# A change to a kernel

A Trainium2 kernel in raw Bass. Each change is traced through the code before it is run; then its result is given, and at the end why.

## The inputs

From the reference program:

~~~python
kernel_name = 'mk_gps_d2_gnn_r16_7c58ec'
~~~

The reference program's inputs, by name, type and shape:

~~~text
x: float32 [6250, 256]
src: int32 [100000]
dst: int32 [100000]
edge_weight: float32 [100000]
L0_gnn_w1: float32 [256, 256]
L0_gnn_gamma1: float32 [256]
L0_gnn_beta1: float32 [256]
L0_gnn_w2: float32 [256, 256]
L0_gnn_eps_weight: float32 [1]
L0_gnn_gamma_h: float32 [256]
L0_gnn_beta_h: float32 [256]
L0_mix_Wq: float32 [4, 256, 256]
L0_mix_Wk: float32 [4, 256, 256]
L0_mix_Wv: float32 [4, 256, 256]
L0_mix_Wo: float32 [4, 256, 256]
L0_mix_bo: float32 [4, 256]
L0_mix_ln1_g: float32 [4, 256]
L0_mix_ln1_b: float32 [4, 256]
L0_mix_W1: float32 [4, 256, 1024]
L0_mix_b1: float32 [4, 1024]
L0_mix_W2: float32 [4, 1024, 256]
L0_mix_b2: float32 [4, 256]
L0_mix_ln2_g: float32 [4, 256]
L0_mix_ln2_b: float32 [4, 256]
L0_ffn_router_w: float32 [8, 256]
L0_ffn_w1: float32 [8, 256, 256]
L0_ffn_b1: float32 [8, 256]
L0_ffn_w2: float32 [8, 256, 256]
L0_ffn_b2: float32 [8, 256]
L1_gnn_W_layer: float32 [256, 256]
L1_gnn_b_layer: float32 [256]
L1_gnn_w_a1: float32 [1, 256]
L1_gnn_b_a1: float32 [1]
L1_gnn_w_a2: float32 [1, 256]
L1_gnn_b_a2: float32 [1]
L1_mix_ln1_g: float32 [256]
L1_mix_ln1_b: float32 [256]
L1_mix_Wx: float32 [256, 256]
L1_mix_bx: float32 [256]
L1_mix_Wq: float32 [32, 4]
L1_mix_Wk: float32 [32, 4]
L1_mix_Wv: float32 [32, 32]
L1_mix_Wo: float32 [256, 256]
L1_mix_bo: float32 [256]
L1_mix_ln2_g: float32 [256]
L1_mix_ln2_b: float32 [256]
L1_mix_W1: float32 [256, 1024]
L1_mix_b1: float32 [1024]
L1_mix_W2: float32 [1024, 256]
L1_mix_b2: float32 [256]
L1_ffn_attention_mask: float32 [8, 1, 1, 256]
L1_ffn_wr: float32 [256, 1]
L1_ffn_br: float32 [1]
L1_ffn_w1: float32 [256, 1024]
L1_ffn_b1: float32 [1024]
L1_ffn_w2: float32 [1024, 256]
L1_ffn_b2: float32 [256]
~~~

## The kernel

This version passes the check below. Parts that the changes do not touch are left out, as marked.

~~~python
from contextlib import ExitStack, contextmanager
import numpy as np
import concourse.bass as bass
from concourse import mybir
F32 = mybir.dt.float32
I32 = mybir.dt.int32
BF16 = mybir.dt.bfloat16
ALU = mybir.AluOpType
ACT = mybir.ActivationFunctionType
AX_X = mybir.AxisListType.X
ds = bass.ds
P = 128
N = 6250
D = 256
# ... lines 15 to 18 left out
NCH = N // CW
# ... lines 20 to 29 left out
class Phase:
# ... lines 31 to 36 left out
    def sb(self, name, shape, dt=F32):
        return self.ctx.enter_context(self.nc.sbuf_tensor(f"{self.name}_{name}", shape, dt))
    def ps(self, name, shape, dt=F32):
        return self.ctx.enter_context(self.nc.psum_tensor(f"{self.name}_{name}", shape, dt))
    def sem(self, name):
        s = self.nc.alloc_semaphore(f"{self.name}_{name}")
        self.sems.append(s)
        return s
# ... lines 45 to 114 left out
HB = NODES // P
PB = 4
NB = 110
# ... lines 118 to 122 left out
class Edges:
    def __init__(self, nc, scratch, keep, sums, orders, table_d):
        def sb(ctx, name, shape, dt=F32):
            return ctx.enter_context(nc.sbuf_tensor(f"edges_{name}", shape, dt))
        self.nc, self.orders, self.table_d = nc, orders, table_d
        self.place = [None, sb(keep, "place1", [P, ET], I32)]
        self.record = [None, sb(keep, "record1", [P, ET, 3])]
        self.acc, self.bucket = sb(sums, "acc", [P, HB, D + 1]), sb(scratch, "bucket", [1, NPR], I32)
        self.rec, self.idx = sb(scratch, "rec", [P, ST, 3]), sb(scratch, "idx", [P, ST], I32)
        self.one = [sb(scratch, f"one{b}", [P, 2 * PB, P]) for b in range(2)]
# ... lines 133 to 140 left out
        sem = lambda name: nc.alloc_semaphore(f"edges_{name}")
# ... lines 142 to 144 left out
        self.landed = [sem(f"landed{q}") for q in range(GR)]
        self.scaled, self.onehot, self.summed, self.added = (sem(n) for n in ("scaled", "onehot", "summed", "added"))
    def dve_rank(self, dve, v):
        vec, mask, run = self.nc.vector, self.mask, self.run
# ... lines 149 to 166 left out
    def dve_place(self, dve):
        vec, rank_i = self.nc.vector, self.place[1]
# ... lines 169 to 220 left out
    def dve_select(self, dve, n):
# ... lines 222 to 225 left out
        T8 = 2 * PB
        self.nc.vector.tensor_tensor(self.one[n % 2][:, :, :], self.iota_t[:, None, :].to_broadcast([P, T8, P]),
                                     self.rec[:, n * T8:(n + 1) * T8, 0:1].to_broadcast([P, T8, P]), ALU.is_equal).then_inc(self.onehot, 1)
    def dve_add(self, dve, u, s_ps):
        h = dve.value_load(self.bucket[0:1, u:u + 1], min_val=0, max_val=HB - 1)
        dve.wait_ge(self.summed, u + 1)
        if u:
            dve.wait_ge(self.added, u)
        self.nc.vector.tensor_tensor(self.acc[:, ds(h, 1), :], self.acc[:, ds(h, 1), :], s_ps[u % 2][:, None, 0:D + 1], ALU.add).then_inc(self.added, 1)
# ... lines 235 to 242 left out
    def pe_sum(self, pe, u, s_ps):
        n, k = u // PB, u % PB
        if k == 0:
            pe.wait_ge(self.onehot, n + 1)
            pe.wait_ge(self.scaled, n + 1)
        if u >= 2:
            pe.wait_ge(self.added, u - 1)
        for t in range(2):
            mm = self.nc.tensor.matmul(s_ps[u % 2][:, 0:D + 1], self.one[n % 2][:, 2 * k + t, :], self.g[n % GR][:, 2 * k + t, :], start=(t == 0), stop=(t == 1))
        mm.then_inc(self.summed, 1)
def open_stage(nc, name, x_d, table_d, keys, weights, orders, edges, c_d):
    S = range(2)
    with Phase(nc, name) as ph:
# ... lines 256 to 262 left out
        ident, eps_t = ph.sb("ident", [P, P]), ph.sb("eps", [P, 1])
# ... lines 264 to 272 left out
        above, less = ([ph.sb(f"{n}{s}", [P, w]) for s in S] for n, w in (("above", HB + 1), ("less", HB)))
# ... lines 274 to 281 left out
        split, counted, summed, laid = ([ph.sem(f"{n}{s}") for s in S] for n in ("split", "counted", "summed", "laid"))
        masked, scanned, picked, placed, signed = ph.sem("masked"), ph.sem("scanned"), ph.sem("picked"), ph.sem("placed"), ph.sem("signed")
# ... lines 284 to 492 left out
    def __init__(self, nc, ph, x, ident, turned_ps, gain, offset, eps=1e-5, by_exp=False, depth=2, read=None):
        self.depth, self.read = depth, read
        self.nc, self.x, self.ident, self.ps, self.gain, self.offset, self.by_exp, self.eps = nc, x, ident, turned_ps, gain, offset, by_exp, eps
# ... lines 496 to 555 left out
def attend_rows(nc, name, span, edges, first, x_d, qT_d, mixer, c_d, gain_d, offset_d, wq_d, wk_d, wv_d, wo_d, bo_d):
    KH, KP, R, scale = 2, P, 32, 32 ** -0.25
    NQ = D // R
    with SpanPhase(nc, name, span) as ph:
        x = [ph.sb(f"x{b}", [TT, 2, D]) for b in range(2)]
        ident, blocks, eighth, bo, diag = ph.sb("ident", [P, P]), ph.sb("blocks", [KP, KH, P]), ph.sb("eighth", [P, P]), ph.sb("bo", [P, 2]), ph.sb("diag", [P, 2, P])
# ... lines 562 to 565 left out
        kmax, run, nbias, fade, ksum = ([ph.sb(f"{n}{b}", [KP, KH]) for b in range(2)] for n in ("kmax", "run", "nbias", "fade", "ksum"))
# ... lines 567 to 573 left out
        s_ps = [ph.ps(f"s_ps{k}", [P, 512]) for k in range(2)]
# ... lines 575 to 679 left out
        def _(act):
# ... lines 681 to 686 left out
            for c in range(NCH):
# ... lines 688 to 697 left out
                last.then_inc(faded, 1)
# ... lines 699 to 702 left out
                nc.scalar.activation(qe[b][:], qs[b][:], ACT.Exp, scale=scale).then_inc(q_exp, 1)
                if c + 2 < NCH:
                    ln.act_root(act, c + 2, b)
                if c:
                    act.wait_ge(qT_made, c - 1 + NOW)
                    act.wait_ge(q_saved[1 - b], (c - 1) // 2 * 16 + 16)
                    nc.scalar.activation(qT[1 - b][:, :, :], qTps, ACT.Copy).then_inc(qT_copied, 1)
                act.wait_ge(ekT_made, c + NOW)
                act.wait_ge(sum_made, c + OLD)
                nc.scalar.activation(ekT[b][:, :, :], ekps, ACT.Copy).then_inc(ekT_copied, 1)
# ... lines 713 to 716 left out
            nc.scalar.activation(qT[(NCH - 1) % 2][:, :, :], qTps, ACT.Copy).then_inc(qT_copied, 1)
# ... lines 718 to 723 left out
            nc.scalar.activation(mixer[:, :, :], ekT_ps[:, :].rearrange("p (h e) -> p h e", h=2), ACT.Copy).then_inc(kept, 1)
            act.wait_ge(kept, 1)
        @block.vector
        def _(dve):
# ... lines 728 to 740 left out
            def added(c, k):
# ... lines 742 to 750 left out
            for c in range(NCH):
# ... lines 752 to 754 left out
                nc.vector.tensor_reduce(kmax[b][:, :], kps, AX_X, ALU.max).then_inc(k_maxed, 1)
                dve.wait_ge(k_maxed, c + NOW)
                dve.wait_ge(k_run, c + PREV)
                dve.wait_ge(faded, c + PREV)
# ... lines 759 to 761 left out
                nc.vector.tensor_scalar(nbias[b][:, :], run[b][:, :], -scale, None, ALU.mult).then_inc(k_bias, 1)
# ... lines 763 to 765 left out
                nc.vector.tensor_reduce(qmax[b][:, :], qps, AX_X, ALU.max).then_inc(q_maxed, 1)
                dve.wait_ge(q_maxed, c + NOW)
                dve.wait_ge(q_exp, c + OLD)
                nc.vector.tensor_tensor(qs[b][:], qps, qmax[b][:, :].unsqueeze(2).to_broadcast([TT, 2 * NQ, R]), ALU.subtract).then_inc(q_less, 1)
# ... lines 770 to 777 left out
                nc.vector.tensor_reduce(qsum[b][:, :], qe[b][:], AX_X, ALU.add).then_inc(q_summed, 1)
# ... lines 779 to 783 left out
                nc.vector.tensor_tensor(qn[b][:], qe[b][:], qrec[b][:, :].unsqueeze(2).to_broadcast([TT, 2 * NQ, R]), ALU.mult).then_inc(q_normed, 1)
                added(c, 2)
                dve.wait_ge(faded, c + NOW)
# ... lines 787 to 800 left out
            nc.vector.tensor_tensor(sumt[:, :, :], sumt[:, :, :], rtotal[:, :].unsqueeze(2).to_broadcast([KP, KH, D]), ALU.mult).then_inc(ended, 1)
            dve.wait_ge(folded, 1)
            nc.vector.tensor_tensor(ctxT[:, :, :], k_ps[:, 0:KH * P].rearrange("p (h d) -> p h d", h=KH), blocks[:, :, :], ALU.mult).then_inc(masked, 1)
def forward_rows(nc, name, span, edges, first, rank, KH, KP, x_d, qT_d, mixer, out_d, c_d, gain_d, offset_d, w1_d, b1_d, w2_d, b2_d):
    F = 4 * D
    FG = F // P
    with (SpanPhase(nc, name, span) if span else Phase(nc, name)) as ph:
# ... lines 808 to 813 left out
        ident, ones, diag, b2row = ph.sb("ident", [P, P]), ph.sb("ones", [P, TT]), ph.sb("diag", [P, 2, P]), ph.sb("b2row", [TT, D])
# ... lines 815 to 817 left out
        s_ps = [ph.ps(f"s_ps{k}", [P, 512]) for k in range(2)]
# ... lines 819 to 830 left out
        def _(sp):
            for b in range(2):
                sp.sem_inc(saved[b], 16)
            def load(c, b):
                sp.dma_start(q[b][:, :, :], qT_d[:, :, ds(c * CW, CW)]).then_inc(loaded[b], 16)
# ... lines 836 to 915 left out
        def _(dve):
# ... lines 917 to 924 left out
            def plus_bias(c, b):
                dve.wait_ge(y_added, c + OLD)
                nc.vector.tensor_tensor(xb[b][:, :, :], x[b][:, :, :], b2row[:, None, :].to_broadcast([TT, 2, D]), ALU.add).then_inc(b2_added, 1)
            def added(c, k):
# ... lines 929 to 964 left out
def attend_low(nc, name, span, x_d, qT_d, mixer, c_d, gain_d, offset_d, wx_d, bx_d, wq_d, wk_d, wv_d, wo_d, bo_d):
    KP, R, NQ = 32, 4, 8
    with SpanPhase(nc, name, span) as ph:
        x = [ph.sb(f"x{b}", [TT, 2, D]) for b in range(3)]
        ident, blocks, eighth, diag = ph.sb("ident", [P, P]), ph.sb("blocks", [KP, D]), ph.sb("eighth", [P, KP]), ph.sb("diag", [P, 2, P])
# ... lines 970 to 975 left out
        kmax, run, nbias, fade, ksum = ([ph.sb(f"{n}{b}", [KP, 1]) for b in range(2)] for n in ("kmax", "run", "nbias", "fade", "ksum"))
# ... lines 977 to 986 left out
        (k_made, q_made, ekT_made, sum_made, qT_made, k_maxed, k_run, k_bias, q_plus, q_maxed, q_less, q_exp, q_summed, q_rec, q_normed, k_exp, faded,
         ekT_copied, qT_copied, sum_added, total_added) = (ph.loop_sem(n) for n in (
             "k_made", "q_made", "ekT_made", "sum_made", "qT_made", "k_maxed", "k_run", "k_bias", "q_plus", "q_maxed", "q_less", "q_exp", "q_summed",
             "q_rec", "q_normed", "k_exp", "faded", "ekT_copied", "qT_copied", "sum_added", "total_added"))
        started, ended, turned, scaled, fed_made, fed_plus, ctx_made, masked, ctx_turned, ctx_copied, mixed, kept = (ph.sem(n) for n in (
            "started", "ended", "turned", "scaled", "fed_made", "fed_plus", "ctx_made", "masked", "ctx_turned", "ctx_copied", "mixed", "kept"))
        ln = RowNorm(nc, ph, x, ident, turn_ps, gain, offset, by_exp=True, depth=3, read=sum_made)
# ... lines 994 to 1000 left out
        def _(sp):
# ... lines 1002 to 1008 left out
            def save(c):
                sp.wait_ge(qT_copied, c + NOW)
                sp.dma_start(qT_d[:, :, ds(c * CW, CW)], qT[c % 2][:, :, :]).then_inc(q_saved[c % 2], 16)
# ... lines 1012 to 1096 left out
        def _(act):
# ... lines 1098 to 1101 left out
            nc.scalar.activation(wxT[:, :, :], k_ps[:, :].rearrange("p (k f) -> p k f", k=2), ACT.Copy).then_inc(prepared, 1)
            act.wait_ge(prep, 2)
            nc.scalar.activation(fold[:, :, :], q_ps[:, 0:2 * P].rearrange("p (i j) -> p i j", i=2)[:, :, 0:2 * KP], ACT.Copy).then_inc(folded, 1)
            nc.scalar.activation(bq[:, :], q_ps[0:TT, 2 * P:2 * P + KP], ACT.Copy).then_inc(folded, 1)
# ... lines 1106 to 1108 left out
            for c in range(NCH):
# ... lines 1110 to 1113 left out
                nc.scalar.activation(ek[b][:, :], kps, ACT.Exp, bias=nbias[b][:, 0:1], accum_out=ksum[b][:, 0:1]).then_inc(k_exp, 1)
                act.wait_ge(sum_added, c + OLD)
                nc.scalar.activation(fade[b][:, :], run[1 - b][:, :], ACT.Exp, bias=nbias[b][:, 0:1]).then_inc(faded, 1)
# ... lines 1117 to 1120 left out
                nc.scalar.activation(qe[b][:], qs[b][:], ACT.Exp).then_inc(q_exp, 1)
                if c + 2 < NCH:
                    ln.act_root(act, c + 2, b)
                if c:
                    act.wait_ge(qT_made, c - 1 + NOW)
                    act.wait_ge(q_saved[1 - b], (c - 1) // 2 * 16 + 16)
                    nc.scalar.activation(qT[1 - b][:, 0, :], qTps, ACT.Copy).then_inc(qT_copied, 1)
                act.wait_ge(ekT_made, c + NOW)
                act.wait_ge(sum_made, c + OLD)
                nc.scalar.activation(ekT[b][:, :, :], ekps, ACT.Copy).then_inc(ekT_copied, 1)
            act.wait_ge(qT_made, NCH - 1 + NOW)
            act.wait_ge(q_saved[(NCH - 1) % 2], (NCH - 1) // 2 * 16 + 16)
            nc.scalar.activation(qT[(NCH - 1) % 2][:, 0, :], qTps, ACT.Copy).then_inc(qT_copied, 1)
            act.wait_ge(turned, 1)
            for k in range(2):
                last = nc.scalar.activation(means[:, k, :], k_ps[:, k * P:k * P + KP], ACT.Identity, bias=offset[:, k:k + 1], scale=gain[:, k:k + 1])
# ... lines 1137 to 1142 left out
            nc.scalar.activation(ctxT[:, :, :], k_ps[:, 0:2 * P].rearrange("p (k d) -> p k d", k=2)[:, :, 0:KP], ACT.Copy).then_inc(ctx_copied, 1)
            act.wait_ge(mixed, 1)
            nc.scalar.activation(mixer[0:KP, 0, :], ekT_ps[0:KP, 0:D], ACT.Copy).then_inc(kept, 1)
            act.wait_ge(kept, 1)
        @block.vector
        def _(dve):
# ... lines 1149 to 1167 left out
            def sums_added(c, b):
                dve.wait_ge(sum_made, c + NOW)
                dve.wait_ge(sum_added, c + PREV)
                nc.vector.scalar_tensor_tensor(sumt[:, :], sumt[:, :], fade[b][:, 0:1], sums, ALU.mult, ALU.add).then_inc(sum_added, 1)
            dve.wait_ge(started, 7)
            dve.wait_ge(folded, 2)
            for c in range(NCH):
# ... lines 1175 to 1177 left out
                nc.vector.tensor_reduce(kmax[b][:, :], kps, AX_X, ALU.max).then_inc(k_maxed, 1)
                dve.wait_ge(k_maxed, c + NOW)
                dve.wait_ge(k_run, c + PREV)
                dve.wait_ge(faded, c + PREV)
# ... lines 1182 to 1187 left out
                nc.vector.tensor_tensor(qb[b][:].rearrange("p (t g) r -> p t (g r)", t=2), q_ps[0:TT, 0:2 * KP].rearrange("p (t j) -> p t j", t=2),
                                        bq[:, None, :].to_broadcast([TT, 2, KP]), ALU.add).then_inc(q_plus, 1)
                dve.wait_ge(q_plus, c + NOW)
                nc.vector.tensor_reduce(qmax[b][:, :], qb[b][:], AX_X, ALU.max).then_inc(q_maxed, 1)
# ... lines 1192 to 1196 left out
                nc.vector.tensor_tensor(qs[b][:], qb[b][:], qmax[b][:, :].unsqueeze(2).to_broadcast([TT, 2 * NQ, R]), ALU.subtract).then_inc(q_less, 1)
# ... lines 1198 to 1201 left out
                nc.vector.tensor_reduce(qsum[b][:, :], qe[b][:], AX_X, ALU.add).then_inc(q_summed, 1)
# ... lines 1203 to 1205 left out
                dve.wait_ge(faded, c + NOW)
                dve.wait_ge(total_added, c + PREV)
                nc.vector.scalar_tensor_tensor(total[:, :], total[:, :], fade[b][:, 0:1], ksum[b][:, :], ALU.mult, ALU.add).then_inc(total_added, 1)
                dve.wait_ge(q_rec, c + NOW)
                dve.wait_ge(qT_made, c + OLD)
                nc.vector.tensor_tensor(qn[b][:], qe[b][:], qrec[b][:, :].unsqueeze(2).to_broadcast([TT, 2 * NQ, R]), ALU.mult).then_inc(q_normed, 1)
# ... lines 1212 to 1223 left out
GR = 5
EARLY_ROWS = 13
def bucket_rows(nc, sp, order, rec, bucket, loaded):
    sp.dma_start(rec[:, 0:ST, :], order[0].rearrange("(p t) c -> p t c", p=P)).then_inc(loaded, 16)
# ... lines 1228 to 1234 stand in the diff
            return ctx.enter_context(nc.sbuf_tensor(f"messages_{name}", shape, dt))
        self.nc, self.order, self.table_d = nc, order, table_d
        self.acc, self.ident, self.bucket = sb("acc", [P, HB, D + 1], ctx=held), sb("ident", [P, P], ctx=held), sb("bucket", [1, NPR], I32)
# ... lines 1238 to 1244 stand in the diff
        self.heldT = [sb(f"heldT{b}", [P, T8, P], BF16) for b in range(2)]
        self.stays, self.a1_c, self.look = sb("stays", [P, NPR]), sb("a1_c", [P, NPR]), sb("look", [P, NPR, LOOK], BF16)
# ... lines 1247 to 1266 stand in the diff
        pool.dma_start(self.bucket[0:1, :], order[1].rearrange("(o u) -> o u", o=1)).then_inc(self.loaded, 16)
        pool.wait_ge(self.loaded, 32)
        nc.gpsimd.tensor_copy(self.idx[:, :], self.rec[:, :, 1]).then_inc(self.ready, 1)
# ... lines 1270 to 1281 stand in the diff
        if n == 0:
            dve.wait_ge(self.ready, 2)
        if n >= ONES:
# ... lines 1285 to 1301 stand in the diff
        vec, b = self.nc.vector, n % 2
        now, new = slice(n * PB, (n + 1) * PB), slice(n * PB + 1, (n + 1) * PB + 1)
        dve.wait_ge(self.peaked, 2 * n + 2)
        if n:
            dve.wait_ge(self.raw, n)
        vec.tensor_tensor_scan(self.best[:, new], self.stays[:, now], self.peak[b][:, :], self.best[:, n * PB:n * PB + 1], ALU.mult, ALU.max).then_inc(self.chained, 1)
# ... lines 1308 to 1310 left out
        vec.tensor_tensor(self.mraw[b][:, :], self.best[:, new], self.a1_c[:, now], ALU.add).then_inc(self.raw, 1)
# ... lines 1312 to 1314 left out
        vec.scalar_tensor_tensor(self.m32[b][:, :], self.mraw[b][:, :], 0.01, self.mraw[b][:, :], ALU.mult, ALU.max).then_inc(self.maxed, 1)
        dve.wait_ge(self.maxed, n + 1)
        vec.tensor_copy(self.look[:, now, 3], self.m32[b][:, :]).then_inc(self.m_hi, 1)
        dve.wait_ge(self.m_hi, n + 1)
        vec.tensor_tensor(self.look[:, now, 4], self.m32[b][:, :], self.look[:, now, 3], ALU.subtract).then_inc(self.m_mid, 1)
        dve.wait_ge(self.m_mid, n + 1)
        vec.tensor_tensor(self.m[:, new], self.look[:, now, 3], self.look[:, now, 4], ALU.add).then_inc(self.m_sum, 1)
        dve.wait_ge(self.m_sum, n + 1)
        if n >= 2:
            dve.wait_ge(self.fallen, n - 1)
        vec.tensor_tensor(self.drop[b][:, :], self.m[:, now], self.m[:, new], ALU.subtract).then_inc(self.dropped, 1)
    def dve_exponents(self, dve, n):
# ... lines 1327 to 1340 stand in the diff
        if n >= 2:
            dve.wait_ge(self.exped, n - 1)
        vec.tensor_tensor(self.d[b][:, :], self.lz[b][:, :], self.found[b][:, :, 1], ALU.subtract).then_inc(self.less, 1)
    def dve_weight(self, dve, n):
        if not 0 <= n < NB:
            return
# ... lines 1347 to 1353 stand in the diff
        u = n * PB + k
        h = dve.value_load(self.bucket[0:1, u:u + 1], min_val=0, max_val=HB - 1)
        if k == 0:
            dve.wait_ge(self.faded, n + 1)
# ... lines 1358 to 1364 stand in the diff
            return
        act.wait_ge(self.onehot, n + 1)
        act.wait_ge(self.shifted, n + 1)
        if n:
            act.wait_ge(self.hturned, 2 * n)
        for j in range(T8):
            ins = self.nc.scalar.activation(self.held[:, j, :], self.one[n % ONES][:, j, :], ACT.Copy, scale=self.a2s[n % 2][:, j:j + 1])
        ins.then_inc(self.held_s, 1)
    def act_sign(self, act, n, k):
        if not 0 <= n < NB:
            return
# ... lines 1376 to 1382 stand in the diff
        b = n % 2
        act.wait_ge(self.dropped, n + 1)
        if n >= 2:
# ... lines 1386 to 1417 stand in the diff
        mm.then_inc(self.looked, 1)
    def pe_sum(self, pe, n, k):
        if not 0 <= n < NB:
# ... lines 1421 to 1430 stand in the diff
        ones = ph.sb("ones", [1, P])
        a1_rows, a2_rows, a1_t = ph.sb("a1_rows", [HB, P]), ph.sb("a2_rows", [NT, TT]), ph.sb("a1_t", [P, NPR])
        bucket_row, bucket_f, is_bucket = ph.sb("bucket_row", [P, NPR], I32), ph.sb("bucket_f", [P, NPR]), ph.sb("is_bucket", [HB, NPR])
        rest, low, least, number, spare = ph.sb("rest", [P, NPR]), ph.sb("low", [NT, 1]), ph.sb("least", [1, 1]), ph.sb("number", [P, 1]), ph.sb("spare", [P, P])
        p_ps, t_ps = ph.ps("p_ps", [P, 512]), ph.ps("t_ps", [P, 512])
        loaded, edge0, pre, found0 = (ph.sem(n) for n in ("loaded", "edge0", "pre", "found0"))
        ident, iota_t, look, shift, stays = ms.ident, ms.iota_t, ms.look, ms.shift, ms.stays
# ... lines 1438 to 1440 left out
        def _(sp):
            sp.wait_ge(edge0, 1)
            for to, src in ((iota_t[:, :], c_d["iota"]), (ident[:, :], c_d["ident"]), (a1_rows[0:HB - 1, :], scores_d[1, 0:FULL].rearrange("(h l) -> h l", l=P)),
                            (a1_rows[HB - 1:HB, 0:N - FULL], scores_d[1, FULL:N].rearrange("(o l) -> o l", o=1)),
                            (a2_rows[:, :], scores_d[0].rearrange("(t p) -> t p", p=TT)), (bucket_row[:, :], ms.order[1].partition_broadcast(P))):
# ... lines 1446 to 1460 left out
        def _(dve):
            nc.vector.memset(a1_rows[:, :], 0.0).then_inc(edge0, 1)
            nc.vector.memset(ones[:, :], 1.0).then_inc(edge0, 1)
            nc.vector.memset(ms.best[:, 0:1], 0.0).then_inc(edge0, 1)
            nc.vector.memset(ms.m[:, 0:1], 0.0).then_inc(edge0, 1)
            nc.vector.memset(stays[:, 0:1], 0.0).then_inc(edge0, 1)
            nc.vector.memset(look[:, :, 5:6], 0.0).then_inc(edge0, 1)
            nc.vector.memset(ms.acc[:, :, :], 0.0).then_inc(edge0, 1)
# ... lines 1469 to 1472 left out
            step(nc.vector.tensor_reduce(low[:, :], a2_rows[:, :], AX_X, ALU.min))
            dve.wait_ge(found0, 1)
            step(nc.vector.tensor_reduce(least[:, :], p_ps[0:1, 0:NT], AX_X, ALU.min))
            step(nc.vector.tensor_tensor_reduce(spare[:, :], ident[:, :], iota_t[:, :], 1.0, 0.0, ALU.mult, ALU.add, number[:, :]))
            dve.wait_ge(found0, 2)
            step(nc.vector.tensor_scalar(shift[:, 0:1], p_ps[:, 64:65], -1.0, 1.0, ALU.mult, ALU.add))
            step(nc.vector.tensor_scalar(shift[:, 1:2], p_ps[:, 64:65], -1.0, None, ALU.add))
# ... lines 1480 to 1485 left out
            step(nc.vector.tensor_scalar(ms.a1_c[:, :], a1_t[:, :], shift[:, 1:2], None, ALU.add))
            step(nc.vector.tensor_copy(look[:, :, 0], a1_t[:, :]))
            dve.wait_ge(pre, 11)
            step(nc.vector.tensor_tensor(rest[:, :], a1_t[:, :], look[:, :, 0], ALU.subtract))
            dve.wait_ge(pre, 12)
            step(nc.vector.tensor_copy(look[:, :, 1], rest[:, :]))
            dve.wait_ge(pre, 13)
            step(nc.vector.tensor_tensor(look[:, :, 2], rest[:, :], look[:, :, 1], ALU.subtract))
            dve.wait_ge(pre, 14)
            dve.wait_ge(edge0, 7)
def forward_messages(nc, name, span, ms, KH, KP, x_d, qT_d, mixer, out_d, c_d, gain_d, offset_d, w1_d, b1_d, w2_d, b2_d):
    F = 4 * D
    FG = F // P
    STEPS = 4
    with SpanPhase(nc, name, span) as ph:
# ... lines 1501 to 1505 left out
        ident, ones, diag, b2row = ms.ident, ph.sb("ones", [P, TT]), ph.sb("diag", [P, 2, P]), ph.sb("b2row", [TT, D])
        gain, offset, b2, b1 = ph.sb("gain", [P, 2]), ph.sb("offset", [P, 2]), ph.sb("b2", [P, 2]), ph.sb("b1", [P, FG])
        w1, w2 = ph.sb("w1", [P, 2, F]), ph.sb("w2", [P, FG, D])
        a_ps, y_ps = ph.ps("a_ps", [P, 512]), ph.ps("y_ps", [P, 512])
        f_ps = [ph.ps(f"f_ps{i}", [P, 512]) for i in range(2)]
        ms.banks(ph)
# ... lines 1512 to 1522 left out
        def _(sp):
            def load(c, b):
                sp.dma_start(q[b][:, :, :], qT_d[:, :, ds(c * CW, CW)]).then_inc(loaded[b], 16)
# ... lines 1526 to 1539 left out
        def _(pe):
# ... lines 1541 to 1546 left out
                    for k in range(KH):
                        mm = nc.tensor.matmul(aps[:, t, :], q[b][:, k, t * TT:(t + 1) * TT], mixer[0:KP, k, :], start=(k == 0), stop=(k == KH - 1))
                mm.then_inc(a_made, 1)
# ... lines 1550 to 1562 stand in the diff
                mm = nc.tensor.matmul(y_ps[0:TT, k * P:(k + 1) * P], ones[:, :], diag[:, k, :], start=True, stop=True)
            mm.then_inc(b2_made, 1)
            pe.wait_ge(weights, 16 * len(loads))
# ... lines 1566 to 1568 left out
            for c in range(NCH):
                b, s = c % 2, STEPS * c - 2
# ... lines 1571 to 1596 left out
                step(s + 2, next_attention, lambda: lower_part(0, 0))
                step(s + 3, lambda: lower_part(0, 1), lambda: lower_part(1, 0))
                if c + 1 < NCH:
# ... lines 1600 to 1606 stand in the diff
            act.preload_act_table_set("natural_log_exp_and_others")
            act.wait_ge(ln.eps_ready, 1)
            act.wait_ge(weights, 16 * len(loads))
            ln.act_root(act, 0, 0)
            ln.act_affine(act, 0, 0, up_done)
            def step(s, first, second, reload=False):
                ms.act_sign(act, s + 1, 0)
                first()
                ms.act_sign(act, s + 1, 1)
                ms.act_held(act, s + 2)
                second()
                if reload:
# ... lines 1619 to 1624 stand in the diff
                    if m == 0 and c:
                        act.wait_ge(y_made, c + PREV)
                    act.wait_ge(up, 4 * c + m + 1)
# ... lines 1628 to 1635 left out
                        ln.act_affine(act, c + 1, 1 - b, up_done)
                step(s, lambda: curve(0), lambda: curve(1), reload=True)
                step(s + 1, lambda: curve(2), lambda: curve(3), reload=True)
# ... lines 1639 to 1645 stand in the diff
            def attention(c, b):
                dve.wait_ge(loaded[b], c // 2 * 32 + 32)
                dve.wait_ge(a_made, c + NOW)
# ... lines 1649 to 1653 left out
            def plus_bias(c, b):
                dve.wait_ge(y_added, c + OLD)
                if c >= 2:
                    dve.wait_ge(saved[b], c // 2 * 16)
                nc.vector.tensor_tensor(y[b][:, :, :], x[b][:, :, :], b2row[:, None, :].to_broadcast([TT, 2, D]), ALU.add).then_inc(b2_added, 1)
            def step(s, first, second):
# ... lines 1660 to 1674 stand in the diff
            dve.wait_ge(weights, 16 * len(loads))
            for k in range(2):
                nc.vector.tensor_scalar(diag[:, k, :], ident[:, :], b2[:, k:k + 1], None, ALU.mult).then_inc(prep, 1)
# ... lines 1678 to 1682 left out
            for c in range(NCH):
                b, s = c % 2, STEPS * c - 2
# ... lines 1685 to 1699 left out
                    nc.vector.tensor_tensor(y[c % 2][:, :, :], yps, y[c % 2][:, :, :], ALU.add).then_inc(y_added, 1)
                step(s, last_output, lambda: None)
                step(s + 1, lambda: None, lambda: None)
# ... lines 1703 to 1709 stand in the diff
    def __init__(self, ph, x_d, xn_d, mix_d, c_d, router_d, w1_d, w2_d, b1_d, b2_d):
        NE, E2 = 8, self.SHOWN
        self.x = [ph.sb(f"x{b}", [P, 2, CW]) for b in range(3)]
        self.xn, self.mix = ([ph.sb(f"{n}{b}", [TT, 2, D]) for b in range(3)] for n in ("xn", "mix"))
        self.ident, self.router, self.before = ph.sb("ident", [P, P]), ph.sb("router", [P, 2, NE]), ph.sb("before", [TT, NE, NE])
# ... lines 1715 to 1731 left out
def message_layer(nc, name, ahead, edges, xn_d, u_d, norm_d, factors, c_d, eps_d, w1_d, w2_d, g1_d, o1_d, g2_d, o2_d, spread):
# ... lines 1733 to 1742 left out
    with Phase(nc, name) as ph:
        acc = edges.acc
        ident, w1, w2, epsw, eps_t = ph.sb("ident", [P, P]), ph.sb("w1", [P, 2, D]), ph.sb("w2", [P, 2, D]), ph.sb("epsw", [P, 1]), ph.sb("eps", [P, 1])
# ... lines 1746 to 1753 left out
        o_ps, m_ps = ([ph.ps(f"{n}{b}", [P, 512]) for b in range(3)] for n in ("o_ps", "m_ps"))
        d_ps = ph.ps("d_ps", [P, 512])
# ... lines 1756 to 1828 left out
        def _(act):
# ... lines 1830 to 1834 left out
            def keep_y(g):
                act.wait_ge(turned, g + 1)
                after(act, z_made, g - 2)
                nc.scalar.activation(y[g % 3][:, :, 0:width[g]], o_ps[g % 3][:, :].rearrange("p (k c) -> p k c", k=2)[:, :, 0:width[g]],
                                     ACT.Copy).then_inc(y_kept, 1)
            keep_y(0)
            for g in range(NG):
# ... lines 1842 to 1844 left out
                nc.scalar.activation(z[:, :, g * GW:g * GW + width[g]], m_ps[g % 3][:, :].rearrange("p (h c) -> p h c", h=2)[:, :, 0:width[g]],
                                     ACT.Copy).then_inc(z_kept, 1)
# ... lines 1847 to 1851 left out
            for c in range(NCH):
                after(act, u_made, c - 2)
                for h in range(2):
                    ins = nc.scalar.activation(y[c % 3][:, h, 0:CW], z[:, h, c * CW:(c + 1) * CW], ACT.Relu, bias=shift1[:, h:h + 1], scale=scale1[:, h:h + 1])
# ... lines 1856 to 1858 left out
        def _(dve):
            def join(g):
# ... lines 1861 to 1863 left out
                nc.vector.scalar_tensor_tensor(yr[g % 3][0:lanes, 0:tiles, :], xn[g % 3][0:lanes, 0:tiles, :], epsw[0:lanes, 0:1],
                                               acc[0:lanes, 2 * g:2 * g + tiles, 0:D], ALU.mult, ALU.add).then_inc(joined, 1)
# ... lines 1866 to 1869 left out
            def factors_of(k, statted, gain, offset, scale, shift):
# ... lines 1871 to 1878 left out
                nc.vector.tensor_tensor(scale, inv[:, :], gain[:, :], ALU.mult).then_inc(sem, 1)
                dve.wait_ge(sem, 3)
                nc.vector.tensor_tensor(t[:, :], mv[:, :, 0], scale, ALU.mult).then_inc(sem, 1)
                dve.wait_ge(sem, 4)
                nc.vector.tensor_tensor(shift, offset[:, :], t[:, :], ALU.subtract).then_inc(sem, 1)
                dve.wait_ge(sem, 5)
            nc.vector.memset(eps_t[:, :], 1e-5).then_inc(eps_set, 1)
            nc.vector.tensor_scalar(deg[:, :], acc[:, :, D], 1.0, None, ALU.max).then_inc(counted, 1)
# ... lines 1887 to 1898 left out
            for c in range(NCH):
                dve.wait_ge(u_made, c + 1)
                nc.vector.tensor_tensor(z[:, :, c * CW:(c + 1) * CW], m_ps[c % 3][:, :].rearrange("p (h c) -> p h c", h=2)[:, :, 0:CW],
                                        norm_row[:, None, c * CW:(c + 1) * CW].to_broadcast([P, 2, CW]), ALU.mult).then_inc(u_kept, 1)
# ... lines 1903 to 1905 left out
def experts_project(nc, name, ahead, u_d, factors, x2_d, rows_d, table_d, w1_d, w2_d, w_d, b_d, wa_d, ba_d, a_d, edges, spread):
# ... lines 1907 to 1913 left out
    with Phase(nc, name) as ph:
# ... lines 1915 to 1917 left out
        ident, router, before, b1, b2 = ahead.ident, ahead.router, ahead.before, ahead.b1, ahead.b2
# ... lines 1919 to 1925 left out
        acc = [ph.sb(f"acc{b}", [TT, 2, D]) for b in range(4)]
# ... lines 1927 to 1939 left out
        turn_ps, l_ps, r_ps = ph.ps("turn_ps", [P, 512]), ph.ps("l_ps", [P, 512]), ph.ps("r_ps", [P, 512])
        f_ps, y_ps = [ph.ps(f"f_ps{b}", [P, 512]) for b in range(3)], [ph.ps(f"y_ps{b}", [P, 512]) for b in range(2)]
# ... lines 1942 to 1949 left out
        l_made, l_read, less, exped, route, comb_ready, comb_turned, combT_copied = (ph.sem(n) for n in (
            "l_made", "l_read", "less", "exped", "route", "comb_ready", "comb_turned", "combT_copied"))
        up, gelu, y_made, y_read = (ph.sem(n) for n in ("up", "gelu", "y_made", "y_read"))
        statted1, aggred1, rooted1, inverted1, normed1, n1_turned, n1_copied, made, added, scored = (ph.sem(n) for n in (
# ... lines 1954 to 1967 left out
        def _(sp):
# ... lines 1969 to 1981 left out
            for c in range(NCH + 2):
                if 3 <= c + 3 < NCH:
                    load(c + 3)
                if 0 <= c - 2 < NCH:
                    sp.wait_ge(added, 2 * (c - 2) + 2)
                    sp.dma_start(rows_of(table_d, c - 2), row[c % 2][:, :, 0:D + 2]).then_inc(h_saved[c % 2], 16)
# ... lines 1988 to 1990 left out
                if c < NCH:
                    sp.wait_ge(y_read, SLOTS_OF * (c + 1))
                    sp.dma_start(rows_of(x2_d, c), acc[c % 4][:, :, :]).then_inc(x2_saved[c % 4], 16)
# ... lines 1994 to 2003 left out
        def _(pe):
# ... lines 2005 to 2056 left out
            def fall(n):
# ... lines 2058 to 2109 left out
        def _(act):
# ... lines 2111 to 2118 left out
            def roots(c0, c1, c2):
# ... lines 2120 to 2125 left out
                if c1 is not None:
                    act.wait_ge(less, c1 + 1)
                    after(act, comb_ready, c1 - 1)
                    nc.scalar.activation(ex[c1 % 2][:, :, :], les[c1 % 2][:, :, :], ACT.Exp).then_inc(exped, 1)
                if c0 is not None:
                    act.wait_ge(rooted0, c0 + 1)
                    after(act, t_made, c0 - 1)
                    nc.scalar.activation(rstd0[c0 % 2][:, :], dev0[c0 % 2][:, :], ACT.Exp, scale=-0.5).then_inc(inverted0, 1)
                if c2 is not None:
                    act.wait_ge(rooted1, c2 + 1)
                    after(act, normed1, c2 - 1)
                    nc.scalar.activation(rstd1[c2 % 2][:, :], dev1[c2 % 2][:, :], ACT.Exp, scale=-0.5).then_inc(inverted1, 1)
            def keep_t(c):
# ... lines 2139 to 2142 left out
                nc.scalar.activation(tT[c % 2][:, :, :], feature_major(turn_ps), ACT.Copy).then_inc(t_copied, 1)
            def keep_comb(c):
# ... lines 2145 to 2147 left out
                nc.scalar.activation(combT[c % 2][:, :], l_ps[0:NE, 256:256 + CW], ACT.Copy).then_inc(combT_copied, 1)
            def keep_n1(c):
# ... lines 2150 to 2152 left out
                nc.scalar.activation(n1T[c % 2][:, :, :], feature_major(turn_ps), ACT.Copy).then_inc(n1_copied, 1)
# ... lines 2154 to 2185 left out
        def _(dve):
# ... lines 2187 to 2211 left out
            def rows0(c):
# ... lines 2213 to 2222 left out
                nc.vector.tensor_tensor(acc[c % 4][:, :, :], x1[c % 2][:, :, :], t[c % 2][:, :, :], ALU.add).then_inc(t_made, 1)
            def routing1(c):
# ... lines 2225 to 2230 left out
                nc.vector.tensor_tensor(les[c % 2][:, :, :], lg[:, :, :], lmax[:, :].unsqueeze(2).to_broadcast([TT, 2, NE]), ALU.subtract).then_inc(less, 1)
            def routing2(c):
                dve.wait_ge(exped, c + 1)
# ... lines 2234 to 2254 left out
                nc.vector.tensor_tensor(comb[c % 2][:], psel[:], pgr[:, :].unsqueeze(2).to_broadcast([TT, 2, NE]), ALU.mult).then_inc(comb_ready, 1)
            def begin(c):
# ... lines 2257 to 2259 left out
                nc.vector.tensor_tensor(acc[c % 4][:, :, :], acc[c % 4][:, :, :], yps[m % 2], ALU.add).then_inc(y_read, 1)
# ... lines 2261 to 2351 left out
def close_tokens(nc, name, ms, out_d, mix_d, add_d, c_d, wr_d, br_d, w1_d, b1_d, w2_d, b2_d):
# ... lines 2353 to 2366 left out
    with Phase(nc, name) as ph:
        acc, ident = ms.acc, ms.ident
# ... lines 2369 to 2377 left out
        dev, rstd, plus, shift, wraw = (ph.sb(n, [P, HB]) for n in ("dev", "rstd", "plus", "shift", "wraw"))
# ... lines 2379 to 2381 left out
        cand, less = [ph.sb(f"cand{b}", [P, 1], I32) for b in range(2)], [ph.sb(f"less{b}", [P, 1], I32) for b in range(2)]
# ... lines 2383 to 2387 left out
        rooted, inverted, shifted = (ph.sem(n) for n in ("rooted", "inverted", "shifted"))
# ... lines 2389 to 2423 left out
        def _(pe):
# ... lines 2425 to 2445 left out
            def fall(c, j, half):
# ... lines 2447 to 2584 left out
        def _(dve):
            def scale(n):
# ... lines 2587 to 2737 left out
def network(nc, a, out_d, parts=None):
# ... lines 2739 to 2744 left out
    orders = [[dram(f"sorted_{n}", [SLOTS, 3]), nc.dram_tensor(f"bucket_{n}", [NPR], I32).ap()] for n in ("dst", "src")]
# ... lines 2746 to 2789 left out
    held, later = ExitStack(), ExitStack()
    ms = Messages(nc, held, later, orders[1], h_rows)
# ... lines 2792 to 2871 left out
~~~

## The check

Each version is built for the chip and then run in the instruction-level simulator with its race detector on. The run must end, and the outputs must be finite and agree with the reference within bounds. A version can fail by a data race, a semaphore race, a deadlock, NaN or inf, wrong values, a read of memory that it has not written, or a refusal by the build. The simulator fills memory that was never written with NaN and refuses most reads of bytes that still belong to an earlier tile. The race detector takes semaphore waits and drains, with what follows from them, as order. Queue order serves between TensorE's matmuls and transposes, except in the row-tile case below; on another engine it does not order a compute instruction's write after an earlier compute instruction's read, whatever the distance. It also counts as data races, when nothing orders them, two engines on one PSUM bank and 32-partition quadrant, reads included; two matmuls from different row tiles of one tiling mode into one bank and quadrant; and two Pool instructions in which different Q7 cores both read or both write the same 16 partitions, the cores being counted from each operand's start partition. A wait on an engine's compute instruction covers its earlier compute instructions. Most reads of SBUF or PSUM bytes last written under another tensor's name are refused, padding included.

## Change 1, to the kernel above

~~~diff
--- before.py
+++ after.py
@@ -1228,7 +1228,11 @@
     sp.dma_start(bucket[0:1, :], order[1].rearrange("(o u) -> o u", o=1)).then_inc(loaded, 16)
 LOOK = 6
 T8 = 2 * PB
-HELD, ONES = 1, 4
+ONES = 5
+ROWS = 6
+LAG = 2
+FADES = 4
+LOOK_AT = 288
 class Messages:
     def __init__(self, nc, held, ctx, order, table_d):
         def sb(name, shape, dt=F32, ctx=ctx):
@@ -1238,7 +1242,7 @@
         self.lane, self.idx = sb("lane", [P, ST]), sb("idx", [P, ST], I32)
         with ExitStack() as early:
             self.rec = sb("rec", [P, ST, 3], ctx=early)
-        self.g = [sb(f"g{q}", [P, T8, D + 2]) for q in range(GR)]
+        self.g = [sb(f"g{q}", [P, T8, D + 2]) for q in range(ROWS)]
         self.iota_t = sb("iota", [P, P])
         self.one = [sb(f"one{b}", [P, T8, P]) for b in range(ONES)]
         self.held = sb("held", [P, T8, P])
@@ -1247,20 +1251,21 @@
         self.best, self.m, self.shift = sb("best", [P, NPR + 1]), sb("m", [P, NPR + 1]), sb("shift", [P, 2])
         self.a2s, self.peak, self.mraw, self.m32, self.drop, self.fall = ([sb(f"{n}{b}", [P, w]) for b in range(2)] for n, w in (
             ("a2s", T8), ("peak", PB), ("mraw", PB), ("m32", PB), ("drop", PB), ("fall", PB)))
-        self.fade = [sb(f"fade{b}", [P, PB]) for b in range(3)]
+        self.fade = [sb(f"fade{b}", [P, PB]) for b in range(FADES)]
         self.found, self.z, self.lz, self.d, self.ev = ([sb(f"{n}{b}", s) for b in range(2)] for n, s in (
             ("found", [P, T8, 2]), ("z", [P, T8]), ("lz", [P, T8]), ("d", [P, T8]), ("ev", [P, T8])))
         sem = lambda name: nc.alloc_semaphore(f"messages_{name}")
         self.loaded, self.ready = sem("loaded"), sem("ready")
-        self.landed = [sem(f"landed{q}") for q in range(GR)]
+        self.landed = [sem(f"landed{q}") for q in range(ROWS)]
         (self.onehot, self.shifted, self.held_s, self.hturned, self.signed, self.peaked, self.chained, self.raw, self.maxed, self.m_hi, self.m_mid,
          self.m_sum, self.dropped, self.fallen, self.faded, self.looked, self.read, self.zs, self.lzs, self.less, self.exped, self.weighted, self.summed,
-         self.added) = (sem(n) for n in (
+         self.added, self.weighed) = (sem(n) for n in (
              "onehot", "shifted", "held_s", "hturned", "signed", "peaked", "chained", "raw", "maxed", "m_hi", "m_mid",
-             "m_sum", "dropped", "fallen", "faded", "looked", "read", "zs", "lzs", "less", "exped", "weighted", "summed", "added"))
+             "m_sum", "dropped", "fallen", "faded", "looked", "read", "zs", "lzs", "less", "exped", "weighted", "summed", "added", "weighed"))
     def banks(self, ph):
-        self.hT_ps, self.look_ps = ph.ps("hT_ps", [P, 512]), ph.ps("look_ps", [P, 512])
+        self.hT_ps = [ph.ps(f"hT_ps{k}", [P, 512]) for k in range(2)]
         self.s_ps = [ph.ps(f"s_ps{k}", [P, 512]) for k in range(2)]
+        self.look_ps = self.s_ps[0][:, LOOK_AT:LOOK_AT + T8 * LOOK]
     def pool_prepare(self, pool):
         nc, order = self.nc, self.order
         pool.dma_start(self.rec[:, :, :], order[0].rearrange("(p t) c -> p t c", p=P)).then_inc(self.loaded, 16)
@@ -1270,12 +1275,12 @@
         nc.gpsimd.tensor_copy(self.lane[:, :], self.rec[:, :, 0]).then_inc(self.ready, 1)
         pool.wait_ge(self.ready, 2)
     def pool_gather(self, pool, n):
-        if n >= GR:
-            pool.wait_ge(self.summed, (n - GR + 1) * PB)
+        if n >= ROWS:
+            pool.wait_ge(self.summed, (n - ROWS + 1) * PB)
         for j in range(T8):
             t = n * T8 + j
-            self.nc.gpsimd.indirect_dma_start(self.g[n % GR][:, j, :], None, self.table_d, bass.IndirectOffsetOnAxis(self.idx[:, t:t + 1], 0)).then_inc(
-                self.landed[n % GR], 16)
+            self.nc.gpsimd.indirect_dma_start(self.g[n % ROWS][:, j, :], None, self.table_d, bass.IndirectOffsetOnAxis(self.idx[:, t:t + 1], 0)).then_inc(
+                self.landed[n % ROWS], 16)
     def dve_hold(self, dve, n):
         if not 0 <= n < NB:
             return
@@ -1285,17 +1290,17 @@
             dve.wait_ge(self.summed, (n - ONES + 1) * PB)
         self.nc.vector.tensor_tensor(self.one[n % ONES][:, :, :], self.iota_t[:, None, :].to_broadcast([P, T8, P]),
                                      self.lane[:, n * T8:(n + 1) * T8].unsqueeze(2).to_broadcast([P, T8, P]), ALU.is_equal).then_inc(self.onehot, 1)
-        dve.wait_ge(self.landed[n % GR], (n // GR + 1) * (16 * T8))
+        dve.wait_ge(self.landed[n % ROWS], (n // ROWS + 1) * (16 * T8))
         if n >= 2:
             dve.wait_ge(self.held_s, n - 1)
-        self.nc.vector.tensor_scalar(self.a2s[n % 2][:, :], self.g[n % GR][:, :, D + 1], self.shift[:, 0:1], 1.0, ALU.add, ALU.max).then_inc(self.shifted, 1)
+        self.nc.vector.tensor_scalar(self.a2s[n % 2][:, :], self.g[n % ROWS][:, :, D + 1], self.shift[:, 0:1], 1.0, ALU.add, ALU.max).then_inc(self.shifted, 1)
     def dve_peak(self, dve, n, k):
         if not 0 <= n < NB:
             return
         if n >= 2:
             dve.wait_ge(self.chained, n - 1)
         dve.wait_ge(self.signed, 2 * n + k + 1)
-        self.nc.vector.tensor_reduce(self.peak[n % 2][:, 2 * k:2 * k + 2], self.hT_ps[:, :].rearrange("p (u e) -> p u e", u=2), AX_X, ALU.max).then_inc(self.peaked, 1)
+        self.nc.vector.tensor_reduce(self.peak[n % 2][:, 2 * k:2 * k + 2], self.hT_ps[k][:, :].rearrange("p (u e) -> p u e", u=2), AX_X, ALU.max).then_inc(self.peaked, 1)
     def dve_chain(self, dve, n):
         if not 0 <= n < NB:
             return
@@ -1327,14 +1332,17 @@
         if not 0 <= n < NB:
             return
         vec, b = self.nc.vector, n % 2
-        dve.wait_ge(self.looked, n + 1)
+        if n >= LAG:
+            dve.wait_ge(self.summed, (n - LAG) * PB + 3)
+        else:
+            dve.wait_ge(self.looked, n + 1)
         if n >= 2:
             dve.wait_ge(self.less, n - 1)
-        vec.tensor_reduce(self.found[b][:, :, :], self.look_ps[:, 0:T8 * LOOK].rearrange("p (j k c) -> p j k c", k=2, c=3), AX_X, ALU.add).then_inc(self.read, 1)
+        vec.tensor_reduce(self.found[b][:, :, :], self.look_ps.rearrange("p (j k c) -> p j k c", k=2, c=3), AX_X, ALU.add).then_inc(self.read, 1)
         dve.wait_ge(self.read, n + 1)
         if n >= 2:
             dve.wait_ge(self.lzs, n - 1)
-        vec.tensor_tensor(self.z[b][:, :], self.found[b][:, :, 0], self.g[n % GR][:, :, D + 1], ALU.add).then_inc(self.zs, 1)
+        vec.tensor_tensor(self.z[b][:, :], self.found[b][:, :, 0], self.g[n % ROWS][:, :, D + 1], ALU.add).then_inc(self.zs, 1)
         dve.wait_ge(self.zs, n + 1)
         vec.scalar_tensor_tensor(self.lz[b][:, :], self.z[b][:, :], 0.01, self.z[b][:, :], ALU.mult, ALU.max).then_inc(self.lzs, 1)
         dve.wait_ge(self.lzs, n + 1)
@@ -1347,7 +1355,7 @@
         one = self.one[n % ONES]
         dve.wait_ge(self.held_s, n + 1)
         dve.wait_ge(self.exped, n + 1)
-        self.nc.vector.tensor_tensor(one[:, :, :], one[:, :, :], self.ev[n % 2][:, :].unsqueeze(2).to_broadcast([P, T8, P]), ALU.mult).then_inc(self.weighted, 1)
+        self.nc.vector.tensor_tensor(one[:, 0:PB, :], one[:, 0:PB, :], self.ev[n % 2][:, 0:PB].unsqueeze(2).to_broadcast([P, PB, P]), ALU.mult).then_inc(self.weighted, 1)
     def dve_add(self, dve, n, k):
         if not 0 <= n < NB:
             return
@@ -1358,7 +1366,7 @@
         dve.wait_ge(self.summed, u + 1)
         if u:
             dve.wait_ge(self.added, u)
-        self.nc.vector.scalar_tensor_tensor(self.acc[:, ds(h, 1), :], self.acc[:, ds(h, 1), :], self.fade[n % 3][:, k:k + 1], self.s_ps[u % 2][:, None, 0:D + 1],
+        self.nc.vector.scalar_tensor_tensor(self.acc[:, ds(h, 1), :], self.acc[:, ds(h, 1), :], self.fade[n % FADES][:, k:k + 1], self.s_ps[u % 2][:, None, 0:D + 1],
                                             ALU.mult, ALU.add).then_inc(self.added, 1)
     def act_held(self, act, n):
         if not 0 <= n < NB:
@@ -1376,7 +1384,7 @@
         if n >= 2:
             act.wait_ge(self.looked, n - 1)
         act.wait_ge(self.hturned, 2 * n + k + 1)
-        self.nc.scalar.activation(self.heldT[n % 2][:, k * PB:(k + 1) * PB, :], self.hT_ps[:, :].rearrange("p (j e) -> p j e", j=PB), ACT.Sign).then_inc(self.signed, 1)
+        self.nc.scalar.activation(self.heldT[n % 2][:, k * PB:(k + 1) * PB, :], self.hT_ps[k][:, :].rearrange("p (j e) -> p j e", j=PB), ACT.Sign).then_inc(self.signed, 1)
     def act_fade(self, act, n):
         if not 0 <= n < NB:
             return
@@ -1386,32 +1394,43 @@
             act.wait_ge(self.faded, n - 1)
         self.nc.scalar.activation(self.fall[b][:, :], self.drop[b][:, :], ACT.Relu, scale=-1.0).then_inc(self.fallen, 1)
         act.wait_ge(self.fallen, n + 1)
-        if n >= 3:
-            act.wait_ge(self.added, (n - 2) * PB)
-        self.nc.scalar.activation(self.fade[n % 3][:, :], self.fall[b][:, :], ACT.Exp, scale=-1.0).then_inc(self.faded, 1)
+        if n >= FADES:
+            act.wait_ge(self.added, (n - FADES + 1) * PB)
+        self.nc.scalar.activation(self.fade[n % FADES][:, :], self.fall[b][:, :], ACT.Exp, scale=-1.0).then_inc(self.faded, 1)
     def act_exp(self, act, n):
         if not 0 <= n < NB:
             return
         act.wait_ge(self.less, n + 1)
         if n >= 2:
             act.wait_ge(self.weighted, n - 1)
+            act.wait_ge(self.weighed, n - 1)
         self.nc.scalar.activation(self.ev[n % 2][:, :], self.d[n % 2][:, :], ACT.Exp).then_inc(self.exped, 1)
+    def act_weight(self, act, n):
+        if not 0 <= n < NB:
+            return
+        one = self.one[n % ONES]
+        act.wait_ge(self.exped, n + 1)
+        for j in range(PB, T8):
+            ins = self.nc.scalar.activation(one[:, j, :], one[:, j, :], ACT.Copy, scale=self.ev[n % 2][:, j:j + 1])
+        ins.then_inc(self.weighed, 1)
     def pe_turn(self, pe, n, k):
         if not 0 <= n < NB:
             return
         if k == 0:
             pe.wait_ge(self.held_s, n + 1)
-        if n or k:
-            pe.wait_ge(self.peaked, 2 * n + k)
+        if n:
+            pe.wait_ge(self.peaked, 2 * n + k - 1)
         for j in range(PB):
-            mm = self.nc.tensor.transpose(self.hT_ps[:, j * P:(j + 1) * P], self.held[:, k * PB + j, :], self.ident[:, :])
+            mm = self.nc.tensor.transpose(self.hT_ps[k][:, j * P:(j + 1) * P], self.held[:, k * PB + j, :], self.ident[:, :])
         mm.then_inc(self.hturned, 1)
     def pe_look(self, pe, n):
         if not 0 <= n < NB:
             return
         pe.wait_ge(self.m_mid, n + 1)
         pe.wait_ge(self.signed, 2 * n + 2)
-        if n:
+        if n >= LAG:
+            pe.wait_ge(self.added, (n - LAG) * PB + 1)
+        elif n:
             pe.wait_ge(self.read, n)
         for j in range(T8):
             mm = self.nc.tensor.matmul(self.look_ps[:, j * LOOK:(j + 1) * LOOK], self.heldT[n % 2][:, j, :], self.look[:, n * PB + j // 2, :], start=True, stop=True)
@@ -1421,10 +1440,13 @@
             return
         u = n * PB + k
         pe.wait_ge(self.weighted, n + 1)
+        pe.wait_ge(self.weighed, n + 1)
         if u >= 2:
             pe.wait_ge(self.added, u - 1)
+        if u == 0:
+            pe.wait_ge(self.read, LAG)
         for t in range(2):
-            mm = self.nc.tensor.matmul(self.s_ps[u % 2][:, 0:D + 1], self.one[n % ONES][:, 2 * k + t, :], self.g[n % GR][:, 2 * k + t, 0:D + 1], start=(t == 0), stop=(t == 1))
+            mm = self.nc.tensor.matmul(self.s_ps[u % 2][:, 0:D + 1], self.one[n % ONES][:, 2 * k + t, :], self.g[n % ROWS][:, 2 * k + t, 0:D + 1], start=(t == 0), stop=(t == 1))
         mm.then_inc(self.summed, 1)
 def prepare_messages(nc, name, span, ms, scores_d, c_d):
     with SpanPhase(nc, name, span) as ph:
@@ -1550,13 +1572,13 @@
             def step(s, first, second):
                 ms.pe_turn(pe, s + 1, 0)
                 first()
-                ms.pe_sum(pe, s - 1, 0)
-                ms.pe_sum(pe, s - 1, 1)
+                ms.pe_sum(pe, s - LAG, 0)
+                ms.pe_sum(pe, s - LAG, 1)
                 ms.pe_turn(pe, s + 1, 1)
                 second()
                 ms.pe_look(pe, s)
-                ms.pe_sum(pe, s - 1, 2)
-                ms.pe_sum(pe, s - 1, 3)
+                ms.pe_sum(pe, s - LAG, 2)
+                ms.pe_sum(pe, s - LAG, 3)
             attention(0, 0)
             pe.wait_ge(prep, 3)
             for k in range(2):
@@ -1600,7 +1622,7 @@
                     pe.wait_ge(a_added, c + 1 + NOW)
                     ln.pe_turn(pe, c + 1, 1 - b)
                 lower_part(1, 1)
-            for s in range(STEPS * NCH - 2, NB + 1):
+            for s in range(STEPS * NCH - 2, NB + LAG):
                 step(s, lambda: None, lambda: None)
         @block.scalar
         def _(act):
@@ -1619,6 +1641,7 @@
                     act.preload_act_table_set("natural_log_exp_and_others")
                 ms.act_fade(act, s + 1)
                 ms.act_exp(act, s)
+                ms.act_weight(act, s)
             for c in range(NCH):
                 b, s = c % 2, STEPS * c - 2
                 def curve(m):
@@ -1639,7 +1662,7 @@
                 step(s + 2, lambda: None, root)
                 step(s + 3, lambda: None, lambda: None)
                 affine()
-            for s in range(STEPS * NCH - 2, NB + 1):
+            for s in range(STEPS * NCH - 2, NB + LAG):
                 step(s, lambda: None, lambda: None)
         @block.vector
         def _(dve):
@@ -1660,15 +1683,15 @@
                 ms.dve_hold(dve, s + 2)
                 ms.dve_peak(dve, s + 1, 0)
                 first()
-                ms.dve_add(dve, s - 1, 0)
-                ms.dve_add(dve, s - 1, 1)
+                ms.dve_add(dve, s - LAG, 0)
+                ms.dve_add(dve, s - LAG, 1)
                 ms.dve_peak(dve, s + 1, 1)
                 ms.dve_chain(dve, s + 1)
                 second()
                 ms.dve_exponents(dve, s)
-                ms.dve_add(dve, s - 1, 2)
+                ms.dve_add(dve, s - LAG, 2)
                 ms.dve_weight(dve, s)
-                ms.dve_add(dve, s - 1, 3)
+                ms.dve_add(dve, s - LAG, 3)
             ln.dve_start(dve)
             nc.vector.memset(ones[:, :], 1.0).then_inc(prep, 1)
             attention(0, 0)
@@ -1703,7 +1726,7 @@
                 step(s + 2, next_rows, lambda: None)
                 step(s + 3, next_norm, next_bias)
             finish(NCH - 1)
-            for s in range(STEPS * NCH - 2, NB + 1):
+            for s in range(STEPS * NCH - 2, NB + LAG):
                 step(s, lambda: None, lambda: None)
 class Ahead:
     SHOWN = 2
~~~

### Trace

1. The hunks, in order.
- Constants: `HELD` goes, `ONES` becomes 5, and `ROWS=6`, `LAG=2`, `FADES=4`, `LOOK_AT=288` appear.
- SBUF: `g` has 6 buffers, `one` 5, `fade` 4. `landed` has 6 semaphores and `weighed` is new.
- `banks`: two `hT_ps` banks, with `look_ps` a slice of `s_ps[0]`.
- Gather and hold are indexed by `ROWS`. Peak, sign and turn use `hT_ps[k]`.
- `dve_exponents` waits on `summed` from n=2. `dve_weight` covers j 0..3 and the new `act_weight` covers j 4..7.
- Fades go modulo 4. `act_exp` also waits on `weighed`.
- `pe_turn`, `pe_look` and `pe_sum` get new waits. Sums and adds run at s-2, and the tails run to `NB + LAG`.

2. PSUM space. Printed banks are a, y, f0, f1, hT0, hT1, s0, s1: eight, each [P,512] fp32. Before they were a, y, f0, f1, hT, look, s0, s1, also eight. The slice covers columns 288..335 and the sum covers 0..256. They are disjoint and inside 512.

3. Can a sum's `start=True` spoil look data awaiting its read? The Trainium skill's PSUM page says that the start flag clears bits over the bank and leaves unwritten data alone. Look results are single start/stop matmuls that nothing accumulates onto, so the cleared bits do not matter. Within a sum pair (t=0, t=1) nothing is issued between the two on PE, so the pair's own bits survive.

4. Bank s0 at a middle step, s=10. PE issues turn(11,0), sum(8,0) u=32, sum(8,1) u=33, turn(11,1), look(10), sum(8,2) u=34, sum(8,3) u=35.
- look(10) waits `added` ≥ 33, so add u=32 has finished its read of s0. exponents(9) sits earlier on DVE, in step 9, so it is covered too.
- sum u=34 waits `added` ≥ 33. It writes s0 behind look(10) on the same engine.
- exponents(10) waits `summed` ≥ 8*4+3 = 35, meaning u=34 is complete. look(10) is earlier on PE and so is complete as well. u=35 goes to s1.
- The next write of s0 is u=36, waiting `added` ≥ 35. That is add u=34, which DVE issues after exponents(10). No PE write can meet a DVE read in this bank.

5. First trips. look(0) has no `added` or `read` wait and nothing in the printed phase touched s0 earlier. exponents(0) waits `looked` ≥ 1. look(1) waits `read` ≥ 1 and exponents(1) waits `looked` ≥ 2. At s=2, u=0 waits `read` ≥ LAG = 2, so both look reads are over. u=1 uses s1. look(2) waits `added` ≥ 1 and u=2 waits the same. exponents(2) waits `summed` ≥ 3. All are reachable.

6. Does the new exponents wait close a cycle? At s=10, DVE runs hold(12), peak(11,0), add 32, add 33, peak(11,1), chain(11), exponents(10).
- peak(11,0) needs sign(11,0), which needs turn(11,0). That needs `held_s` ≥ 12 from ACT step 9 and `peaked` ≥ 21 from DVE step 9.
- add 32 needs sum 32: `weighted` and `weighed` ≥ 9 from step 8, and `added` ≥ 31 from step 9.
- sum 33 needs `added` ≥ 32, the last instruction of DVE step 9.
- look(10) and sum 34 need add 32, which DVE issued before exponents(10).
- weight(10) needs exp(10), which needs `less` from exponents(10) and `weighed` ≥ 9.
- sum 35 needs only `added` ≥ 34. No cycle appears. `second()` still precedes look on PE and exponents on DVE, as before.

7. The hT banks. turn(n,k) replaces turn(n-1,k). Its readers are sign(n-1,k) and peak(n-1,k). That peak brings `peaked` to 2(n-1)+k+1 = 2n+k-1, exactly the awaited number, and it waited on `signed` itself. turn(0,0) and turn(0,1) use separate banks, so skipping the wait at n=0 is harmless. ACT and DVE reads of one bank are ordered by `dve.wait_ge(self.signed, 2 * n + k + 1)`. The single `held` buffer is still guarded by `hturned` ≥ 2n.

8. `act_weight` writes `one` in place. Could it overwrite what `act_held` still reads? ACT queue order would not order that write after the read. `act.wait_ge(self.exped, n + 1)` is on an ACT instruction issued two steps after held(n), and the wait covers earlier ones. It also makes `ev` visible. The DVE half is `one[:, 0:PB, :]`, disjoint from j 4..7. PE waits on both counters. exp(n) overwrites `ev` of n-2 and waits `weighted` and `weighed` ≥ n-1, covering both readers. Copy with a [P,1] fp32 SBUF scale is legal on ScalarE. The ScalarE page says that copy is in every table set, so the reload does not hurt it.

9. Do five `one` buffers suffice? hold(12), at s=10, reuses slot 2 from n=7 and waits `summed` ≥ (12-4)*4 = 32, all sums of 7. Those are issued in PE step 9, earlier than hold(12) blocks. sum 31 needs only `added` ≥ 30. The last ACT write of that slot is behind PE's `weighed` wait.

10. Rows. gather(12) into g[0] waits `summed` ≥ 28, all sums of n=6. hold(12) needs `landed[0]` ≥ 3*128 = 384, after gathers 0, 6, 12. exponents(6) also reads g[0], and it precedes `weighted` of 6, hence sum 6. The earlier landed wait is likewise before the new increments, so no semaphore race arises. n=109 gives slot 1 and count 19*128, matching gathers 1, 7, ..., 109.

11. Fades. fade(12), in ACT step 11, reuses slot 0 of n=8 and waits `added` ≥ 9*4 = 36, all adds of 8. Those are in DVE step 10, so there is no stall. add(12) uses slot 0 in step 14, before fade(16) in step 15.

12. Tail. All three engines run s to 111. sum and add (109, k) occur at s=111. exponents(109), at s=109, waits `summed` ≥ 431, from sum(107,2) in that same PE step. At s=110 and 111 nothing else fires and every sum has its weights.

13. Space and names. Growth is 8*258*4 = 8256 B for `g`, 4096 B for `one` and a little for `fade`, about 12.4 KB per partition. The other phase tensors are left out, so the total cannot be formed; this remains a risk. `rec` shares bytes with the first `g` buffers, but `pool.wait_ge(self.ready, 2)` precedes the gathers. g[5] is filled by gathers and one[4] by the compare before any read. Any left-out use of `HELD` or of `GR` in Messages' callers is unseen.

14. Weighing. The riskiest new access is exponents(n) reading `look_ps` inside the bank that sums write. It is closed in front by `summed` ≥ (n-LAG)*PB+3 and behind by `pe.wait_ge(self.added, u - 1)`. The ACT in-place scaling is closed by the `exped` wait. The residue is SBUF space and any left-out use of `HELD` or of `GR`, which the printed lines cannot settle. The forecast is that the version passes.

Verdict before the run: it passes the check (chance of passing: 85 in 100).

### Result

The version passed the check. It also gave the right result on a Trainium2 chip.

## Why change 1 passed

A near version failed with a data race:

~~~text
PsumBankConflict: PSUM bank conflict (core 0): Activation READ(forward1_hT_ps0) and the earlier DVE READ(forward1_hT_ps0) both use PSUM bank 4, partitions 0-31, and nothing orders them: the earlier instruction is DVE instruction #5940 and engine Activation is only synchronized with DVE instructions through #5937.
Prior Instruction I-68809 : DVE TensorReduce wait:S[messages_hturned]>=1 out=[dt.float32@messages_peak0_set:[[4, 128], [1, 2]]] in=[dt.float32@forward1_hT_ps0_set:[[512, 128], [256, 2], [1, 256]]] op=AluOpType.max axis=AxisListType.X  update:S[messages_peaked]++1
[cut]
~~~

From that version to this one (the hunks that bear on the fault; 4 others are left out):

~~~diff
--- before.py
+++ after.py
@@ -1300,5 +1300,5 @@
         if n >= 2:
             dve.wait_ge(self.chained, n - 1)
-        dve.wait_ge(self.hturned, 2 * n + k + 1)
+        dve.wait_ge(self.signed, 2 * n + k + 1)
         self.nc.vector.tensor_reduce(self.peak[n % 2][:, 2 * k:2 * k + 2], self.hT_ps[k][:, :].rearrange("p (u e) -> p u e", u=2), AX_X, ALU.max).then_inc(self.peaked, 1)
     def dve_chain(self, dve, n):
@@ -1418,5 +1421,4 @@
         if n:
             pe.wait_ge(self.peaked, 2 * n + k - 1)
-            pe.wait_ge(self.signed, 2 * n + k - 1)
         for j in range(PB):
             mm = self.nc.tensor.transpose(self.hT_ps[k][:, j * P:(j + 1) * P], self.held[:, k * PB + j, :], self.ident[:, :])
~~~

The easiest place to break is the pair of readers on each `hT_ps[k]` bank: ACT's Sign and DVE's max both read it after the same transpose. `dve.wait_ge(self.signed, 2 * n + k + 1)` puts the DVE read after the ACT read. In the near version that line waits on `hturned`, so one increment releases both readers. Its message shows this: DVE TensorReduce waits `S[messages_hturned]>=1`, reads `forward1_hT_ps0` and writes `messages_peak0`. It is unordered with an Activation READ of the same bank 4, partitions 0-31, since Activation is synchronized with DVE only through #5937, not #5940. The rule, stated by the message and by the PSUM page, is that two engines on one bank and quadrant conflict, even read against read.

The same line lets `pe_turn` drop its `signed` wait. Turn (n,k) waits `peaked` at 2n+k-1, which is peak (n-1,k), and that peak waited for its own sign.

The other exposed place is `look_ps` inside `s_ps[0]`. It is held by `dve.wait_ge(self.summed, (n - LAG) * PB + 3)`, by `pe.wait_ge(self.added, (n - LAG) * PB + 1)`, by `pe.wait_ge(self.added, u - 1)` and, at the start, by `pe.wait_ge(self.read, LAG)`. What happens without these is not run.

The trace in hindsight. The forecast was right. Step 7 closed the hazard that the near version met: it named the `signed` wait as what orders the ACT and DVE reads of one bank, and recounted `peaked` to 2n+k-1. Steps 4 and 5 closed the shared look bank: at s=10 the waits are `added` 33, `summed` 35 and then `added` 35, and the start waits `read` 2. Steps 6, 9, 10, 11 and 12 also recount correctly, with `summed` 431 met by u=430 at s=109. Step 13 rested on left-out lines for the space total and for other uses of `HELD` and `GR`; the pass settles both. Its growth of 8256 plus 4096 bytes, plus a little for `fade`, is correct.

To carry over. When two engines read one PSUM bank and 32-partition quadrant and it is later rewritten, check that one reader is ordered after the other's completion, by waits or drains and what follows from them, and not only after the shared producer, and that the rewrite is ordered after the last reader in that chain.
